# A change to a kernel

A Trainium2 kernel in Tile for eight cores. Each change is traced through the code before it is run; then its result is given, and at the end why.

## The inputs

From the reference program:

~~~python
kernel_name = 'mk_vit_tower_d1_tok_img2048_r4_2ebb69'
~~~

The reference program's inputs, by name, type and shape, before any split over the cores:

~~~text
x: bfloat16 [4, 1, 128, 128]
L0_tok_blocks: bfloat16 [512, 64]
L0_attn_w_qkv: bfloat16 [1536, 512]
L0_attn_w_proj: bfloat16 [512, 512]
L0_attn_b_proj: bfloat16 [512]
L0_ffn_up_weight: bfloat16 [2048, 512]
L0_ffn_down_weight: bfloat16 [512, 2048]
L0_ffn_up_scale: bfloat16 [2048]
L0_ffn_down_scale: bfloat16 [512]
L0_ffn_output_scale: bfloat16 [1]
~~~

## The kernel

This version passes the check below.

~~~python
import concourse.bass as bass
import concourse.tile as tile
from concourse import mybir
from concourse.libnrt import PhysicalAddress, get_dma_mask_from_physical, logical_to_physical_core_id
BF = mybir.dt.bfloat16
F32 = mybir.dt.float32
ALU = mybir.AluOpType
AF = mybir.ActivationFunctionType
AX = mybir.AxisListType
ET = mybir.EngineType
NODE = 128
TINY = 2.0 ** -126
HALF_SCALE = 2.0 ** 63
def input_shard_spec():
    return {
        "x": (("core_a", "hbm"), None, None, None),
        "L0_attn_w_proj": (None, ("core_b", "hbm")),
        "L0_ffn_up_weight": (("core_b", "hbm"), None),
        "L0_ffn_down_weight": (None, ("core_b", "hbm")),
        "L0_ffn_up_scale": (("core_b", "hbm"),),
    }
def phys_of(arm, r):
    lg = arm.logical - arm.logical % 8 + r
    return logical_to_physical_core_id(lg, arm.node_id_4, trn_type="TRN2")
def mask_to(arm, r):
    return get_dma_mask_from_physical(arm.pa.phys, phys_of(arm, r))
def dst(arm, r, ap, sem):
    pa = PhysicalAddress.from_phys(phys_of(arm, r))
    assert pa.rid == arm.pa.rid
    return bass.Dst(ap, rid=pa.rid, pnc=pa.pnc, write_sem=sem.sem)
def send(cc, arm, r, out_ap, in_ap, sem, loc):
    pa = PhysicalAddress.from_phys(phys_of(arm, r))
    assert pa.rid == arm.pa.rid
    cc.remote_dma(out_ap, in_ap, remote_sem=sem, pid=pa.pnc, routing_id=pa.rid, dma_engine_mask=mask_to(arm, r), local_sem=loc)
def n_engines(arm, src, d):
    return bin(get_dma_mask_from_physical(phys_of(arm, src), phys_of(arm, d))).count("1")
def kernel(tc, ins, outs):
    nc = tc.nc
    with tc.sbuf_pool(name="sb", bufs=1) as sb, tc.psum_pool(name="ps", bufs=1) as ps:
        atr = sb.tile([128, 2, 2, 128], BF, name="atr")
        yrecv = sb.tile([128, 512], BF, name="yrecv")
        fin = sb.tile([128, 2, 8, 256], BF, name="fin")
        wpr = sb.tile([128, 4, 513], BF, name="wpr")
        upr = sb.tile([128, 4, 512], BF, name="upr")
        dnr = sb.tile([128, 4, 512], BF, name="dnr")
        with tc.manual_schedule():
            with tc.collective(replica_groups=[list(range(8))],
                               shared_outs=[atr[:], yrecv[:], fin[:], wpr[:], upr[:], dnr[:]], sems=10) as cc:
                body(tc, nc, ins, outs, sb, ps, cc, atr, yrecv, fin, wpr, upr, dnr)
def body(tc, nc, ins, outs, sb, ps, cc, atr, yrecv, fin, wpr, upr, dnr):
    out = outs[0]
    x = ins["x"]
    blocks = ins["L0_tok_blocks"]
    w_qkv = ins["L0_attn_w_qkv"]
    w_proj = ins["L0_attn_w_proj"]
    b_proj = ins["L0_attn_b_proj"]
    up_w = ins["L0_ffn_up_weight"]
    down_w = ins["L0_ffn_down_weight"]
    up_s = ins["L0_ffn_up_scale"]
    down_s = ins["L0_ffn_down_scale"]
    out_s = ins["L0_ffn_output_scale"]
    mm, tp = nc.tensor.matmul, nc.tensor.transpose
    V, S, G = nc.vector, nc.scalar, nc.gpsimd
    s_at, s_y, s_f, s_wp, s_up, s_dn, s_loc = cc.sems[0:2], (cc.sems[2], cc.sems[9]), cc.sems[3:5], cc.sems[5], cc.sems[6], cc.sems[7], cc.sems[8]
    def arms():
        return tc.SwitchCoreId([ET.Pool], n=NODE)
    def trp(dt=BF):
        return ps.tile([128, 1024 if dt is BF else 512], dt, tag="tr", bufs=2, name="tr")
    sm = ps.tile([128, 512], F32, tag="sm", bufs=1, name="sm")
    def mmp():
        return ps.tile([128, 512], F32, tag="mm", bufs=5, name="mm")
    xj = sb.tile([16, 128, 8], BF, name="xj")
    b_nat = sb.tile([128, 4, 64], BF, name="b_nat")
    nc.sync.dma_start(out=b_nat[:], in_=blocks[:, :].rearrange("(c p) k -> p c k", p=128))
    S.dma_start(out=xj[:], in_=x[0, 0, :, :].rearrange("r (j b) -> j r b", b=8))
    pid = nc.sync.partition_id()
    own = nc.sync.snap((pid // 2) % 2)
    w_nat = sb.tile([128, 3, 2, 512], BF, name="w_nat")
    for s, o in ((0, 1), (1, 2), (2, 0)):
        nc.sync.dma_start(
            out=w_nat[:, s, :, :],
            in_=w_qkv[bass.ds(own * 256 + 512 * o, 256), :].rearrange("(b p) n -> p b n", p=128),
        )
    wp_nat = sb.tile([128, 4, 128], BF, name="wp_nat")
    nc.sync.dma_start(out=wp_nat[:], in_=w_proj[:, :].rearrange("(b p) e -> p b e", p=128))
    up_nat = sb.tile([128, 4, 512], BF, name="up_nat")
    dn_nat = sb.tile([128, 4, 512], BF, name="dn_nat")
    for k in range(2):
        nc.sync.dma_start(out=up_nat[:, 2 * k:2 * k + 2, :], in_=up_w[k * 256:(k + 1) * 256, :].rearrange("(b p) d -> p b d", p=128))
    for k in range(2):
        nc.sync.dma_start(out=dn_nat[:, 2 * k:2 * k + 2, :], in_=down_w[k * 256:(k + 1) * 256, :].rearrange("(b p) h -> p b h", p=128))
    eps5 = sb.tile([128, 1], F32, name="eps5")
    V.memset(eps5[:], 1e-5)
    ones = sb.tile([128, 256], BF, name="ones")
    V.memset(ones[:], 1.0)
    warm = sb.tile([128, 1], F32, name="warm")
    S.activation(warm[:], eps5[:], AF.Sqrt)
    wps = mmp()
    def heat(n, w=256):
        for i in range(n):
            mm(wps[0:64, 0:w], lhsT=ones[:, 0:64], rhs=ones[:, 0:w], start=True, stop=True)
    heat(8)
    identx = sb.tile([128, 129], BF, name="identx")
    def heat2(n, w=256):
        for i in range(n):
            mm(wps[64:66, 0:w], lhsT=ones[:, 0:2], rhs=ones[:, 0:w], start=True, stop=True)
    ident = identx[:, 0:128]
    V.memset(identx[:, 128:129], 1.0 / 512.0)
    G.memset(ident, 1.0)
    G.affine_select(out=ident, in_=ident, pattern=[[-1, 128]], compare_op=ALU.is_equal, fill=0.0, base=0, channel_multiplier=1)
    ones_m = sb.tile([128, 2], BF, name="ones_m")
    V.memset(ones_m[:], 1.0 / 512.0)
    uT = sb.tile([128, 256], BF, name="uT")
    V.memset(uT[64:128, :], 0.0)
    V.memset(uT[64:67, :], 1.0)
    bcT = sb.tile([128, 512], BF, name="bcT")
    V.memset(bcT[64:128, :], 0.0)
    c64 = sb.tile([128, 1], BF, name="c64")
    V.memset(c64[:], 1.0 / 64.0)
    usq_h = sb.tile([128, 128], BF, name="usq_h")
    nmh = sb.tile([128, 2], BF, name="nmh")
    V.memset(nmh[64:128, :], 0.0)
    bph = sb.tile([128, 2], BF, name="bph")
    V.memset(bph[:], 0.0)
    cs = sb.tile([66, 1], F32, name="cs")
    V.memset(cs[0:64, :], -1.0 / 32.0)
    V.memset(cs[64:66, :], 1.0)
    sgn = sb.tile([66, 2], F32, name="sgn")
    V.memset(sgn[64:66, 0:1], -1.0)
    V.memset(sgn[64:65, 0:1], 1.0)
    V.memset(sgn[64:66, 1:2], -1.0)
    V.memset(sgn[64:65, 1:2], 0.0)
    sqn = sb.tile([128, 4, 2], BF, name="sqn")
    mean_f = sb.tile([128, 1], F32, name="mean_f")
    V.memset(mean_f[:], 1.0 / 512.0)
    s1 = sb.tile([128, 2], F32, name="s1")
    v_ext = sb.tile([128, 2, 2, 129], BF, name="v_ext")
    pid_a = S.partition_id()
    own_a = S.snap((pid_a // 2) % 2)
    oth_a = S.snap(1 - own_a)
    bp = sb.tile([1, 512], BF, name="bp")
    G.dma_start(out=bp[:], in_=b_proj[:].rearrange("(o c) -> o c", o=1))
    sc_rows = sb.tile([8, 128], BF, name="sc_rows")
    G.dma_start(out=sc_rows[0:4, :], in_=up_s[:].rearrange("(r c) -> r c", c=128))
    G.dma_start(out=sc_rows[4:8, :], in_=down_s[:].rearrange("(r c) -> r c", c=128))
    os_b = sb.tile([128, 1], BF, name="os_b")
    G.dma_start(out=os_b[:], in_=out_s[:].partition_broadcast(128))
    mask = sb.tile([128, 4, 32], BF, name="mask")
    G.memset(mask[:], 1.0)
    G.affine_select(out=mask[:], in_=mask[:], pattern=[[-32, 4], [0, 32]], compare_op=ALU.is_ge, fill=0.0, base=0, channel_multiplier=1)
    G.affine_select(out=mask[:], in_=mask[:], pattern=[[32, 4], [0, 32]], compare_op=ALU.is_ge, fill=0.0, base=31, channel_multiplier=-1)
    bps = sb.tile([1, 1], F32, name="bps")
    bpc = sb.tile([1, 512], BF, name="bpc")
    bsq = sb.tile([128, 4, 64], F32, name="bsq")
    sqb = sb.tile([128, 4], F32, name="sqb")
    nm = sb.tile([66, 1], F32, name="nm")
    S.activation(bsq[:], b_nat[:], AF.Square, scale=0.125, accum_out=s1[:, 0:1])
    V.tensor_copy(s1[:, 1:2], s1[:, 0:1])
    V.tensor_reduce(sqb[:], bsq[:], axis=AX.X, op=ALU.add)
    p_b = [mmp(), mmp()]
    def pb(c):
        return p_b[c // 2][:, (c % 2) * 129:(c % 2) * 129 + 128]
    for c in range(4):
        mm(p_b[c // 2][0:64, (c % 2) * 129:(c % 2 + 1) * 129], lhsT=b_nat[:, c, :], rhs=identx[:], start=True, stop=True)
    nmt = sb.tile([64, 2], F32, name="nmt")
    nmj = sb.tile([64, 2, 2], F32, name="nmj")
    for k in range(2):
        S.activation(nmj[:, k, :], p_b[k][0:64, 128:258:129], AF.Copy, scale=1.0 / 32.0, accum_out=nmt[:, k:k + 1])
    heat(1, 128)
    mm(sm[64:66, 4:5], lhsT=s1[:], rhs=mean_f[:], start=True, stop=True)
    heat2(2)
    heat2(1, 240)
    V.tensor_copy(sqn[:, :, 0], sqb[:])
    r_a = sb.tile([66, 1], BF, name="r_a")
    V.tensor_scalar(r_a[64:66, :], sm[64:66, 4:5], sgn[64:66, 0:1], None, op0=ALU.mult)
    V.tensor_tensor(sqn[:, :, 1], sqb[:], sqn[:, :, 0], op=ALU.subtract)
    V.scalar_tensor_tensor(nm[64:66, :], sm[64:66, 4:5], sgn[64:66, 1:2], r_a[64:66, :], op0=ALU.mult, op1=ALU.subtract)
    V.tensor_tensor(nm[0:64, :], nmt[:, 0:1], nmt[:, 1:2], op=ALU.add)
    for c in (2, 3, 0, 1):
        mm(pb(c)[64:66, :], lhsT=sqn[:, c, :], rhs=ident, start=True, stop=True)
    p_u = trp()
    for i in range(8):
        tp(p_u[:, i * 16:(i + 1) * 16], xj[:, i * 16:(i + 1) * 16, :].rearrange("p a b -> p (a b)"), ident[0:16, 0:16])
    V.tensor_scalar(bcT[0:66, 256:512].rearrange("p (c k) -> p c k", c=2), p_b[1][0:66, 0:258].rearrange("p (c k) -> p c k", c=2)[:, :, 0:128],
                    cs[:], nm[:], op0=ALU.mult, op1=ALU.add)
    S.activation(bcT[0:66, 0:128], p_b[0][0:66, 0:128], AF.Identity, scale=cs[:], bias=nm[:])
    V.tensor_scalar(bcT[0:66, 128:256], p_b[0][0:66, 129:257], cs[:], nm[:], op0=ALU.mult, op1=ALU.add)
    uv = uT[0:64, :].rearrange("p (t i k j) -> p t i k j", t=2, k=2, j=16)
    for t, o in ((0, own_a), (1, oth_a)):
        for k in range(2):
            S.copy(uv[:, t, :, k, :], p_u[k * 64:(k + 1) * 64, bass.ds(o * 64, 64)].rearrange("p (i j) -> p i j", j=16))
    wT = sb.tile([128, 4, 768], BF, name="wT")
    def w_tp(s, p):
        for b in range(2):
            for c in range(4):
                tp(p[:, c * 256 + b * 128:c * 256 + (b + 1) * 128], w_nat[:, s, b, c * 128:(c + 1) * 128], ident)
        return p
    def w_ev(s, p):
        V.tensor_copy(wT[:, :, s * 256:(s + 1) * 256], p[:].rearrange("p (c o) -> p c o", c=4))
    xcT = sb.tile([128, 4, 256], BF, name="xcT")
    st1 = sb.tile([128, 6], F32, name="st1")
    mv1 = sb.tile([128, 2, 2], F32, name="mv1")
    hsq = sb.tile([128, 512], BF, name="hsq")
    ssq = sb.tile([128, 1], F32, name="ssq")
    sd1 = sb.tile([128, 2], F32, name="sd1")
    esd = sb.tile([128, 2], F32, name="esd")
    rstd1 = sb.tile([128, 2], F32, name="rstd1")
    wp_s = sb.tile([128, 1], F32, name="wp_s")
    wp_c = sb.tile([128, 513], BF, name="wp_c")
    os_f = sb.tile([128, 1], F32, name="os_f")
    usc = sb.tile([128, 4], F32, name="usc")
    dsc = sb.tile([128, 4], F32, name="dsc")
    usq = sb.tile([64, 128], F32, name="usq")
    bpj = sb.tile([1, 512], BF, name="bpj")
    k_sb = sb.tile([128, 2, 256], BF, name="k_sb")
    def clamp(w, k):
        h = w[:, :, k * 256:(k + 1) * 256]
        V.tensor_scalar(h, h, -TINY, TINY, op0=ALU.max, op1=ALU.min)
    S.activation(bpj[:], bp[:], AF.Copy, scale=-1.0 / 512.0, accum_out=bps[:])
    G.tensor_scalar(bpc[:], bp[:], bps[:], None, op0=ALU.add)
    pk = w_tp(0, trp())
    w_ev(0, pk)
    px = [mmp(), mmp()]
    for c in range(4):
        mm(px[c // 2][:, (c % 2) * 256:(c % 2 + 1) * 256], lhsT=bcT[:, c * 128:(c + 1) * 128], rhs=uT[:], start=True, stop=True)
    hc = [mmp(), mmp()]
    for t in range(2):
        mm(hc[t][:], lhsT=uT[:, t * 128:(t + 1) * 128], rhs=bcT[:], start=True, stop=True)
    S.copy(xcT[:, 0:2, :].rearrange("p c t -> p (c t)"), px[0][:])
    S.copy(xcT[:, 2:4, :].rearrange("p c t -> p (c t)"), px[1][:])
    S.activation(hsq[:], hc[1][:], AF.Square, accum_out=ssq[:])
    pv = w_tp(1, trp())
    nc.sync.dma_start(out=bcT[66:67, :], in_=bpc[:])
    V.bn_stats(st1[:], hc[0][:])
    V.bn_aggr(mv1[:, 0, :], st1[:])
    w_ev(1, pv)
    mm(sm[:, 8:16], lhsT=sc_rows[:], rhs=ident[0:8, 0:8], start=True, stop=True)
    p_wp = trp()
    for b in range(4):
        tp(p_wp[:, b * 128:(b + 1) * 128], wp_nat[:, b, :], ident)
    for b in range(4):
        mm(sm[:, 2:3], lhsT=wp_nat[:, b, :], rhs=ones_m[:, 0:1], start=(b == 0), stop=(b == 3))
    V.tensor_scalar(usc[:], sm[:, 8:12], HALF_SCALE, None, op0=ALU.mult)
    V.tensor_copy(os_f[:], os_b[:])
    V.tensor_scalar(dsc[:], sm[:, 12:16], os_f[:], HALF_SCALE, op0=ALU.mult, op1=ALU.mult)
    S.activation(sd1[:, 1:2], ssq[:], AF.Sqrt, bias=eps5[:], scale=1.0 / 512.0)
    S.activation(sd1[:, 0:1], mv1[:, 0, 1:2], AF.Sqrt, bias=eps5[:])
    V.reciprocal(rstd1[:], sd1[:])
    r2 = sb.tile([128, 2], F32, name="r2")
    V.tensor_tensor(r2[:], rstd1[:], rstd1[:], op=ALU.mult)
    diag_u = sb.tile([128, 4, 128], BF, name="diag_u")
    diag_d = sb.tile([128, 4, 128], BF, name="diag_d")
    for i in range(4):
        G.tensor_scalar(diag_u[:, i, :], ident, usc[:, i:i + 1], 1.0, op0=ALU.mult, op1=ALU.mult)
    def kv(t, h):
        p = mmp()
        for c in range(4):
            mm(p[:, 0:256], lhsT=xcT[:, c, t * 128:(t + 1) * 128], rhs=wT[:, c, h * 256:(h + 1) * 256], start=(c == 0), stop=(c == 3))
        if h == 0:
            S.activation(k_sb[:, t, :], p[:, 0:256], AF.Relu)
        return p
    kv(0, 0)
    pq = w_tp(2, ps.tile([128, 1024], BF, tag="mm", bufs=5, name="mm"))
    w_ev(2, pq)
    v0 = kv(0, 1)
    S.activation(wp_s[:], sm[:, 2:3], AF.Copy, scale=-1.0)
    S.activation(wp_c[:, 512:513], sm[:, 2:3], AF.Copy)
    S.activation(wp_c[:, 0:512], p_wp[:, 0:512], AF.Identity, bias=wp_s[:])
    S.activation(usq[:], uT[0:64, 0:128], AF.Square)
    for arm in arms():
        r = arm.logical % 8
        q = r & 3
        base = r & 4
        cc.remote_dma_fused([
            bass.RemoteDMATransfer(dma_engine_mask=0xFFFF, srcs=[bass.Src(wp_c[:])],
                                   dsts=[dst(arm, base + k, wpr[:, q ^ (k & 2), :], s_wp) for k in range(4)]),
        ], local_sem=s_loc)
    cc.wait_inc(s_wp, 64, acquire=[wpr[:]])
    G.tensor_scalar(esd[:], sd1[:], 1e-15, None, op0=ALU.mult)
    for g in range(2):
        G.tensor_copy(v_ext[:, :, g, 128], rstd1[:])
    for i in range(4):
        G.tensor_scalar(diag_d[:, i, :], ident, dsc[:, i:i + 1], 1.0, op0=ALU.mult, op1=ALU.mult)
    kv(1, 0)
    v1 = kv(1, 1)
    V.tensor_scalar(v_ext[:, 0, :, 0:128], v0[:, 0:256].rearrange("p (g e) -> p g e", g=2), r2[:, 0:1], None, op0=ALU.mult)
    S.activation(v_ext[:, 1, :, 0:128], v1[:, 0:256].rearrange("p (g e) -> p g e", g=2), AF.Copy, scale=r2[:, 1:2])
    clamp(up_nat, 0)
    clamp(up_nat, 1)
    qT = sb.tile([128, 2, 256], BF, name="qT")
    def q_mm(g):
        p = mmp()
        for c in range(4):
            mm(p[:, 0:256], lhsT=wT[:, c, 512 + g * 128:512 + (g + 1) * 128], rhs=xcT[:, c, :], start=(c == 0), stop=(c == 3))
        return p
    q0 = q_mm(0)
    up_o = sb.tile([128, 4, 512], BF, name="up_o")
    dn_o = sb.tile([128, 4, 512], BF, name="dn_o")
    def up_trans(c):
        p = trp(F32)
        for j in range(4):
            mm(p[:, j * 128:(j + 1) * 128], lhsT=up_nat[:, j, c * 128:(c + 1) * 128], rhs=diag_u[:, j, :], start=True, stop=True)
        return c, p
    def up_ev(cp):
        S.activation(up_o[:, cp[0], :], cp[1][:], AF.Copy, scale=HALF_SCALE)
    def dn_trans(j, eng):
        p = mmp() if j == 0 else trp(F32)
        for db in range(4):
            mm(p[:, db * 128:(db + 1) * 128], lhsT=dn_nat[:, db, j * 128:(j + 1) * 128], rhs=diag_d[:, db, :], start=True, stop=True)
        return j, p, eng
    def dn_ev(a):
        j, p, eng = a
        if eng is S:
            S.activation(dn_o[:, j, :], p[:], AF.Copy, scale=HALF_SCALE)
        else:
            V.tensor_scalar(dn_o[:, j, :], p[:], HALF_SCALE, None, op0=ALU.mult)
    def ffn_send(o, dr, sem):
        for arm in arms():
            r = arm.logical % 8
            send(cc, arm, r ^ 1, dr[:], o[:], sem, s_loc)
        cc.wait_inc(sem, 16, acquire=[dr[:]])
    ks4 = sb.tile([128, 2, 4], BF, name="ks4")
    vk = sb.tile([128, 2, 128], BF, name="vk")
    kv_ps = []
    for g in range(2):
        p = mmp()
        for t in range(2):
            mm(p[:, 0:129], lhsT=k_sb[:, t, g * 128:(g + 1) * 128], rhs=v_ext[:, t, g, :], start=(t == 0), stop=(t == 1))
        kv_ps.append(p)
    q1 = q_mm(1)
    for g, p in ((0, q0), (1, q1)):
        S.activation(qT[:, g, :], p[:, 0:256], AF.Relu)
    for g in range(2):
        V.tensor_scalar(ks4[:, g, :], mask[:, :, 0], kv_ps[g][:, 128:129], None, op0=ALU.mult)
    for g in range(2):
        V.tensor_tensor(vk[:, g, :], kv_ps[g][:, 0:128], mask[:].rearrange("p a b -> p (a b)"), op=ALU.mult)
    clamp(dn_nat, 0)
    u0 = up_trans(0)
    u1 = up_trans(1)
    up_ev(u0)
    at = sb.tile([128, 2, 2, 128], BF, name="at")
    for t in range(2):
        for g in range(2):
            mm(sm[:, 16 + t * 8 + g * 4:16 + t * 8 + g * 4 + 4], lhsT=qT[:, g, t * 128:(t + 1) * 128], rhs=ks4[:, g, :], start=True, stop=True)
    den = sb.tile([128, 16], F32, name="den")
    rec_f = sb.tile([128, 16], F32, name="rec_f")
    rec = sb.tile([128, 2, 2, 4, 32], BF, name="rec")
    V.tensor_tensor(den[:].rearrange("p (t h) -> p t h", t=2), sm[:, 16:32].rearrange("p (t h) -> p t h", t=2),
                    esd[:].unsqueeze(2).to_broadcast([128, 2, 8]), op=ALU.add)
    V.reciprocal(rec_f[:], den[:])
    for t in (1, 0):
        V.tensor_copy(rec[:, t, :, :, :].rearrange("p g h e -> p (g h) e"), rec_f[:, t * 8:(t + 1) * 8].unsqueeze(2).to_broadcast([128, 8, 32]))
    num = {}
    for t in (1, 0):
        p = mmp()
        for g in range(2):
            mm(p[:, g * 128:(g + 1) * 128], lhsT=vk[:, g, :], rhs=qT[:, g, t * 128:(t + 1) * 128], start=True, stop=True)
        num[t] = p
    at_f = sb.tile([128, 2, 256], F32, name="at_f")
    for t in (1, 0):
        S.copy(at_f[:, t, :], num[t][:, 0:256])
    up_ev(u1)
    u2 = up_trans(2)
    d0 = dn_trans(0, V)
    up_ev(u2)
    clamp(dn_nat, 1)
    for t in (1, 0):
        r_ps = mmp()
        for g in range(2):
            mm(r_ps[:, g * 128:(g + 1) * 128], lhsT=rec[:, t, g, :, :].rearrange("p h e -> p (h e)"), rhs=ident, start=True, stop=True)
        V.tensor_tensor(at[:, t, :, :].rearrange("p c t -> p (c t)"), r_ps[:, 0:256], at_f[:, t, :], op=ALU.mult)
        for arm in arms():
            r = arm.logical % 8
            send(cc, arm, r ^ 2, atr[:, 1 - t, :, :], at[:, t, :, :], s_at[1 - t], s_loc)
    for t in range(2):
        cc.wait_inc(s_at[t], 16, acquire=[atr[:, t, :, :]])
    V.tensor_copy(usq_h[0:64, :], usq[:])
    V.tensor_tensor(usq_h[64:128, :], usq[:], usq_h[0:64, :], op=ALU.subtract)
    V.tensor_scalar(nmh[0:66, 0:1], nm[:], -1.0, None, op0=ALU.mult)
    V.scalar_tensor_tensor(nmh[0:66, 1:2], nm[:], -1.0, nmh[0:66, 0:1], op0=ALU.mult, op1=ALU.subtract)
    V.tensor_scalar(bph[0:1, 0:1], bps[:], -1.0, None, op0=ALU.mult)
    V.scalar_tensor_tensor(bph[0:1, 1:2], bps[:], -1.0, bph[0:1, 0:1], op0=ALU.mult, op1=ALU.subtract)
    h1cT = sb.tile([128, 4, 256], BF, name="h1cT")
    hps = [mmp(), mmp()]
    def hreg(d):
        return hps[d // 2][:, (d % 2) * 256:(d % 2 + 1) * 256]
    for d in (2, 3):
        mm(sm[:, 48 + d:49 + d], lhsT=bpc[0:1, d * 128:(d + 1) * 128], rhs=ones[0:1, 0:1], start=True, stop=True)
    bpT = sb.tile([128, 2], F32, name="bpT")
    V.tensor_copy(bpT[:], sm[:, 50:52])
    for d in range(2):
        mm(hreg(d), lhsT=bcT[:, d * 128:(d + 1) * 128], rhs=uT[:], start=(d % 2 == 0), stop=False)
    up_ev(up_trans(3))
    dn_ev(d0)
    ffn_send(up_o, upr, s_up)
    for d in (2, 3, 0, 1):
        for c in range(2):
            mm(hreg(d), lhsT=wpr[:, c, d * 128:(d + 1) * 128], rhs=at[:, :, c, :], start=(d == 2 and c == 0), stop=False)
    dn_ev(dn_trans(1, S))
    for d in (2, 3, 0, 1):
        for c in range(2):
            mm(hreg(d), lhsT=wpr[:, 2 + c, d * 128:(d + 1) * 128], rhs=atr[:, :, c, :], start=False, stop=(c == 1 and d % 2 == 1))
    S.copy(h1cT[:, 0:2, :].rearrange("p c t -> p (c t)"), hps[0][:])
    for d in (2, 3):
        V.scalar_tensor_tensor(h1cT[:, d, :], hreg(d), bpT[:, d - 2:d - 1], xcT[:, d, :], op0=ALU.add, op1=ALU.add)
    dn_ev(dn_trans(2, V))
    dn_ev(dn_trans(3, S))
    ffn_send(dn_o, dnr, s_dn)
    st2 = sb.tile([128, 6], F32, name="st2")
    mv2 = sb.tile([128, 2], F32, name="mv2")
    sd2 = sb.tile([128, 1], F32, name="sd2")
    rstd2 = sb.tile([128, 1], F32, name="rstd2")
    h1 = sb.tile([128, 512], F32, name="h1")
    hT = sb.tile([128, 8, 256], BF, name="hT")
    def up_group(x_):
        for j in range(2):
            p = mmp()
            hj = (x_ % 2) * 2 + j
            for c in range(4):
                w = (up_o if x_ < 2 else upr)[:, c, hj * 128:(hj + 1) * 128]
                mm(p[:, 0:256], lhsT=w, rhs=h1cT[:, c, :], start=(c == 0), stop=(c == 3))
            d = hT[:, 2 * x_ + j, :]
            if j == 0:
                S.activation(d, p[:, 0:256], AF.Relu)
            else:
                V.tensor_scalar(d, p[:, 0:256], 0.0, None, op0=ALU.max)
    up_group(0)
    up_group(1)
    p_h = trp()
    for c in range(4):
        tp(p_h[:, c * 128:(c + 1) * 128], h1cT[:, c, 0:128], ident)
    V.bn_stats(st2[:], p_h[:, 0:512])
    V.bn_aggr(mv2[:], st2[:])
    mt = [(usq_h[:], c64[:]), (uT[:, 0:128], nmh[:, 0:1]), (uT[:, 0:128], nmh[:, 1:2]), (ones[:, 0:128], bph[:, 0:1]), (ones[:, 0:128], bph[:, 1:2])]
    mt += [(at[:, 0, c, :] if c < 2 else atr[:, 0, c - 2, :], wpr[:, c, 512:513]) for c in range(4)]
    for i, (a, b) in enumerate(mt):
        mm(sm[:, 40:41], lhsT=a, rhs=b, start=(i == 0), stop=(i == len(mt) - 1))
    m_s = sb.tile([128, 1], F32, name="m_s")
    V.tensor_copy(m_s[:], sm[:, 40:41])
    up_group(2)
    up_group(3)
    S.activation(h1[:], p_h[:, 0:512], AF.Identity, bias=m_s[:])
    S.activation(sd2[:], mv2[:, 1:2], AF.Sqrt, bias=eps5[:])
    V.reciprocal(rstd2[:], sd2[:])
    ysend = sb.tile([128, 512], BF, name="ysend")
    fsrc = sb.tile([128, 2, 256], BF, name="fsrc")
    def dw(hb):
        return (dn_o if hb < 4 else dnr)[:, hb % 4, :]
    def dn_mm(t, half, stop):
        p = mmp()
        for hb in range(8):
            mm(p[:, 0:256], lhsT=hT[:, hb, t * 128:(t + 1) * 128], rhs=dw(hb)[:, half * 256:(half + 1) * 256], start=(hb == 0), stop=(stop and hb == 7))
        return p
    for half in range(2):
        cols = slice(half * 256, (half + 1) * 256)
        p = dn_mm(1, half, True)
        S.copy(ysend[:, cols], p[:, 0:256])
        for arm in arms():
            r = arm.logical % 8
            send(cc, arm, r ^ 2, yrecv[:, cols], ysend[:, cols], s_y[half], s_loc)
        cc.wait_inc(s_y[half], 16, acquire=[yrecv[:, cols]])
    for half in range(2):
        cols = slice(half * 256, (half + 1) * 256)
        p = dn_mm(0, half, False)
        mm(p[:, 0:256], lhsT=ident, rhs=yrecv[:, cols], start=False, stop=True)
        V.scalar_tensor_tensor(fsrc[:, half, :], p[:, 0:256], rstd2[:], h1[:, cols], op0=ALU.mult, op1=ALU.add)
        for arm in arms():
            r = arm.logical % 8
            send(cc, arm, 0, fin[:, half, (r & 4) | ((r & 1) << 1) | ((r >> 1) & 1), :], fsrc[:, half, :], s_f[half], s_loc)
            if r == 0:
                cc.wait_inc(s_f[half], sum(n_engines(arm, q, 0) for q in range(8)), acquire=[fin[:, half, :, :]])
    for half in range(2):
        for arm in tc.SwitchCoreId([ET.SP], n=NODE):
            if arm.logical % 8 == 0:
                nc.sync.dma_start(out=out[:, :, half * 256:(half + 1) * 256].rearrange("b (t p) d -> p (b t) d", p=128), in_=fin[:, half, :, :])
    for arm in arms():
        r = arm.logical % 8
        cc.wait_inc(s_loc, 16 * 7 + 2 * n_engines(arm, r, 0),
                    acquire_for_writing=[wp_c[:], up_o[:], dn_o[:], at[:], ysend[:], fsrc[:]], block_collective=True)
~~~

## The check

Each version is built for the chip and then run in the instruction-level simulator with its race detector on. The run must end, and the outputs must be finite and agree with the reference within bounds. A version can fail by a data race, a semaphore race, a deadlock, NaN or inf, wrong values, a read of memory that it has not written, or a refusal by the build. The simulator fills memory that was never written with NaN and refuses most reads of bytes that still belong to an earlier tile. Tile gives a tile its slot at its first write; tiles of one tag take their slots in the order in which the code first writes them, while other ready work may be reordered; a deadlock over slots is found when the kernel is built.

## Change 1, to the kernel above

~~~diff
--- before.py
+++ after.py
@@ -157,34 +157,35 @@
     S.activation(bsq[:], b_nat[:], AF.Square, scale=0.125, accum_out=s1[:, 0:1])
     V.tensor_copy(s1[:, 1:2], s1[:, 0:1])
     V.tensor_reduce(sqb[:], bsq[:], axis=AX.X, op=ALU.add)
-    p_b = [mmp(), mmp()]
-    def pb(c):
-        return p_b[c // 2][:, (c % 2) * 129:(c % 2) * 129 + 128]
+    p_b = [mmp(), mmp(), mmp()]
+    def pb(c, w=128):
+        return p_b[min(c, 2)][:, (c // 3) * 129:(c // 3) * 129 + w]
     for c in range(4):
-        mm(p_b[c // 2][0:64, (c % 2) * 129:(c % 2 + 1) * 129], lhsT=b_nat[:, c, :], rhs=identx[:], start=True, stop=True)
-    nmt = sb.tile([64, 2], F32, name="nmt")
-    nmj = sb.tile([64, 2, 2], F32, name="nmj")
+        mm(pb(c, 129)[0:64, :], lhsT=b_nat[:, c, :], rhs=identx[:], start=True, stop=True)
+    nmt = sb.tile([64, 3], F32, name="nmt")
+    nmj = sb.tile([64, 4], F32, name="nmj")
+    S.activation(nmj[:, 0:2], p_b[2][0:64, 128:258:129], AF.Copy, scale=1.0 / 32.0, accum_out=nmt[:, 2:3])
     for k in range(2):
-        S.activation(nmj[:, k, :], p_b[k][0:64, 128:258:129], AF.Copy, scale=1.0 / 32.0, accum_out=nmt[:, k:k + 1])
+        S.activation(nmt[:, k:k + 1], p_b[k][0:64, 128:129], AF.Copy, scale=1.0 / 32.0)
     heat(1, 128)
     mm(sm[64:66, 4:5], lhsT=s1[:], rhs=mean_f[:], start=True, stop=True)
     heat2(2)
-    heat2(1, 240)
+    heat2(1, 128)
     V.tensor_copy(sqn[:, :, 0], sqb[:])
     r_a = sb.tile([66, 1], BF, name="r_a")
     V.tensor_scalar(r_a[64:66, :], sm[64:66, 4:5], sgn[64:66, 0:1], None, op0=ALU.mult)
     V.tensor_tensor(sqn[:, :, 1], sqb[:], sqn[:, :, 0], op=ALU.subtract)
     V.scalar_tensor_tensor(nm[64:66, :], sm[64:66, 4:5], sgn[64:66, 1:2], r_a[64:66, :], op0=ALU.mult, op1=ALU.subtract)
-    V.tensor_tensor(nm[0:64, :], nmt[:, 0:1], nmt[:, 1:2], op=ALU.add)
+    V.tensor_scalar(nm[0:64, :], nmt[:, 0:1], nmt[:, 1:2], nmt[:, 2:3], op0=ALU.add, op1=ALU.add)
     for c in (2, 3, 0, 1):
         mm(pb(c)[64:66, :], lhsT=sqn[:, c, :], rhs=ident, start=True, stop=True)
     p_u = trp()
     for i in range(8):
         tp(p_u[:, i * 16:(i + 1) * 16], xj[:, i * 16:(i + 1) * 16, :].rearrange("p a b -> p (a b)"), ident[0:16, 0:16])
-    V.tensor_scalar(bcT[0:66, 256:512].rearrange("p (c k) -> p c k", c=2), p_b[1][0:66, 0:258].rearrange("p (c k) -> p c k", c=2)[:, :, 0:128],
+    V.tensor_scalar(bcT[0:66, 256:512].rearrange("p (c k) -> p c k", c=2), p_b[2][0:66, 0:258].rearrange("p (c k) -> p c k", c=2)[:, :, 0:128],
                     cs[:], nm[:], op0=ALU.mult, op1=ALU.add)
     S.activation(bcT[0:66, 0:128], p_b[0][0:66, 0:128], AF.Identity, scale=cs[:], bias=nm[:])
-    V.tensor_scalar(bcT[0:66, 128:256], p_b[0][0:66, 129:257], cs[:], nm[:], op0=ALU.mult, op1=ALU.add)
+    V.tensor_scalar(bcT[0:66, 128:256], p_b[1][0:66, 0:128], cs[:], nm[:], op0=ALU.mult, op1=ALU.add)
     uv = uT[0:64, :].rearrange("p (t i k j) -> p t i k j", t=2, k=2, j=16)
     for t, o in ((0, own_a), (1, oth_a)):
         for k in range(2):
@@ -203,7 +204,6 @@
     hsq = sb.tile([128, 512], BF, name="hsq")
     ssq = sb.tile([128, 1], F32, name="ssq")
     sd1 = sb.tile([128, 2], F32, name="sd1")
-    esd = sb.tile([128, 2], F32, name="esd")
     rstd1 = sb.tile([128, 2], F32, name="rstd1")
     wp_s = sb.tile([128, 1], F32, name="wp_s")
     wp_c = sb.tile([128, 513], BF, name="wp_c")
@@ -276,9 +276,11 @@
                                    dsts=[dst(arm, base + k, wpr[:, q ^ (k & 2), :], s_wp) for k in range(4)]),
         ], local_sem=s_loc)
     cc.wait_inc(s_wp, 64, acquire=[wpr[:]])
-    G.tensor_scalar(esd[:], sd1[:], 1e-15, None, op0=ALU.mult)
     for g in range(2):
         G.tensor_copy(v_ext[:, :, g, 128], rstd1[:])
+    dg_e = sb.tile([128, 2, 128], BF, name="dg_e")
+    for t in (1, 0):
+        G.tensor_scalar(dg_e[:, t, :], ident, sd1[:, t:t + 1], 1e-15, op0=ALU.mult, op1=ALU.mult)
     for i in range(4):
         G.tensor_scalar(diag_d[:, i, :], ident, dsc[:, i:i + 1], 1.0, op0=ALU.mult, op1=ALU.mult)
     kv(1, 0)
@@ -339,17 +341,14 @@
     u1 = up_trans(1)
     up_ev(u0)
     at = sb.tile([128, 2, 2, 128], BF, name="at")
-    for t in range(2):
+    for t in (1, 0):
+        o = 16 + t * 8
+        mm(sm[:, o:o + 8], lhsT=dg_e[:, t, :], rhs=ones[:, 0:8], start=True, stop=False)
         for g in range(2):
-            mm(sm[:, 16 + t * 8 + g * 4:16 + t * 8 + g * 4 + 4], lhsT=qT[:, g, t * 128:(t + 1) * 128], rhs=ks4[:, g, :], start=True, stop=True)
-    den = sb.tile([128, 16], F32, name="den")
-    rec_f = sb.tile([128, 16], F32, name="rec_f")
-    rec = sb.tile([128, 2, 2, 4, 32], BF, name="rec")
-    V.tensor_tensor(den[:].rearrange("p (t h) -> p t h", t=2), sm[:, 16:32].rearrange("p (t h) -> p t h", t=2),
-                    esd[:].unsqueeze(2).to_broadcast([128, 2, 8]), op=ALU.add)
-    V.reciprocal(rec_f[:], den[:])
-    for t in (1, 0):
-        V.tensor_copy(rec[:, t, :, :, :].rearrange("p g h e -> p (g h) e"), rec_f[:, t * 8:(t + 1) * 8].unsqueeze(2).to_broadcast([128, 8, 32]))
+            mm(sm[:, o + g * 4:o + g * 4 + 4], lhsT=qT[:, g, t * 128:(t + 1) * 128], rhs=ks4[:, g, :], start=False, stop=(g == 1))
+    rec = sb.tile([128, 2, 2, 4], BF, name="rec")
+    with nc.allow_low_precision(reason="one bf16 rounding of the reciprocal"):
+        V.reciprocal(rec[:].rearrange("p t g h -> p (t g h)"), sm[:, 16:32])
     num = {}
     for t in (1, 0):
         p = mmp()
@@ -361,13 +360,12 @@
         S.copy(at_f[:, t, :], num[t][:, 0:256])
     up_ev(u1)
     u2 = up_trans(2)
-    d0 = dn_trans(0, V)
     up_ev(u2)
     clamp(dn_nat, 1)
     for t in (1, 0):
         r_ps = mmp()
         for g in range(2):
-            mm(r_ps[:, g * 128:(g + 1) * 128], lhsT=rec[:, t, g, :, :].rearrange("p h e -> p (h e)"), rhs=ident, start=True, stop=True)
+            mm(r_ps[:, g * 128:(g + 1) * 128], lhsT=rec[:, t, g, :].unsqueeze(2).to_broadcast([128, 4, 32]), rhs=ident, start=True, stop=True)
         V.tensor_tensor(at[:, t, :, :].rearrange("p c t -> p (c t)"), r_ps[:, 0:256], at_f[:, t, :], op=ALU.mult)
         for arm in arms():
             r = arm.logical % 8
@@ -381,17 +379,17 @@
     V.tensor_scalar(bph[0:1, 0:1], bps[:], -1.0, None, op0=ALU.mult)
     V.scalar_tensor_tensor(bph[0:1, 1:2], bps[:], -1.0, bph[0:1, 0:1], op0=ALU.mult, op1=ALU.subtract)
     h1cT = sb.tile([128, 4, 256], BF, name="h1cT")
-    hps = [mmp(), mmp()]
+    hps = [mmp(), mmp(), mmp()]
     def hreg(d):
-        return hps[d // 2][:, (d % 2) * 256:(d % 2 + 1) * 256]
+        return hps[min(d, 2)][:, (d // 3) * 256:(d // 3 + 1) * 256]
     for d in (2, 3):
         mm(sm[:, 48 + d:49 + d], lhsT=bpc[0:1, d * 128:(d + 1) * 128], rhs=ones[0:1, 0:1], start=True, stop=True)
     bpT = sb.tile([128, 2], F32, name="bpT")
     V.tensor_copy(bpT[:], sm[:, 50:52])
     for d in range(2):
-        mm(hreg(d), lhsT=bcT[:, d * 128:(d + 1) * 128], rhs=uT[:], start=(d % 2 == 0), stop=False)
+        mm(hreg(d), lhsT=bcT[:, d * 128:(d + 1) * 128], rhs=uT[:], start=True, stop=False)
     up_ev(up_trans(3))
-    dn_ev(d0)
+    dn_ev(dn_trans(0, V))
     ffn_send(up_o, upr, s_up)
     for d in (2, 3, 0, 1):
         for c in range(2):
@@ -399,8 +397,9 @@
     dn_ev(dn_trans(1, S))
     for d in (2, 3, 0, 1):
         for c in range(2):
-            mm(hreg(d), lhsT=wpr[:, 2 + c, d * 128:(d + 1) * 128], rhs=atr[:, :, c, :], start=False, stop=(c == 1 and d % 2 == 1))
-    S.copy(h1cT[:, 0:2, :].rearrange("p c t -> p (c t)"), hps[0][:])
+            mm(hreg(d), lhsT=wpr[:, 2 + c, d * 128:(d + 1) * 128], rhs=atr[:, :, c, :], start=False, stop=(c == 1 and d != 2))
+    for d in range(2):
+        S.copy(h1cT[:, d, :], hreg(d)[:, 0:256])
     for d in (2, 3):
         V.scalar_tensor_tensor(h1cT[:, d, :], hreg(d), bpT[:, d - 2:d - 1], xcT[:, d, :], op0=ALU.add, op1=ALU.add)
     dn_ev(dn_trans(2, V))
~~~

### Trace

1. The diff, in order.
 - `p_b` grows from two `mm` tiles to three; `pb(c, w)` has new indices.
 - `nmt` becomes [64,3] and `nmj` [64,4]; one accumulating ACTIVATE and two plain ones replace the loop.
 - The last `heat2` narrows to 128 columns.
 - `nm[0:64]` becomes a three-term sum; two `bcT` reads are re-indexed.
 - `esd` goes; `dg_e` [128,2,128] bf16 is written on GpSimd.
 - The denominator in `sm[:, 16:32]` gets a third matmul; `den`, `rec_f` and the expanded `rec` go; `rec` is now [128,2,2,4].
 - `d0` moves later; the lhsT of `r_ps` becomes a broadcast view.
 - `hps` grows to three tiles, with new flags and two `S.copy` evacuations.
 - No semaphore line changes.

2. Indices of `pb`: `min(c, 2)` and `(c // 3) * 129`. c=0 gives tile 0 column 0; c=1 tile 1 column 0; c=2 tile 2 column 0; c=3 tile 2 column 129. Width 129 puts the identity's extra column at 128, 128, 128 and 257. `p_b[2][0:64, 128:258:129]` names columns 128 and 257, the sums for c=2 and 3. The two single-column reads take c=0 and 1. `nmj[:, 0:2]` holds two elements, matching the input, and every `nmt` column is written before the sum. The `bcT` reads take tile 2 at 0:258, tile 0 at 0:128 and tile 1 at 0:128; partitions 0:64 come from the first loop and 64:66 from the second, so no unwritten byte is read.

3. Is `nm[0:64]` still the same number? Before, it added (c0+c1)/32 and (c2+c3)/32; now c0/32 + c1/32 + (c2+c3)/32. Both pointer scalars are fp32 [64,1] SBUF slices, so the same-dtype rule for two pointer scalars holds. Equal up to rounding.

4. Slots at the front. PSUM has 8 banks: `tr` 2, `sm` 1, `mm` 5. `wps` and three `p_b` tiles take four. `px[0]` takes the fifth; `px[1]` needs `wps`, whose last writer `heat2(1, 128)` precedes it on PE. `hc[0]` and `hc[1]` need `p_b` slots, freed by the three `bcT` evacuations, on which the `px` matmuls already depend. `kv(0, 0)` can take the third. `pq` can take a slot freed by `S.copy` of a `px` tile or by the `k_sb` activation; neither waits for `pq`. No cycle.

5. Slots in the middle. `q0`, two `kv_ps` and `q1` are four. `num[1]` takes the fifth, `num[0]` a slot freed by the `qT` activations. The two `r_ps` follow the `qT`, `ks4` and `vk` reads. With `d0` moved, the first writes afterwards run `hps[0]`, `hps[1]`, the `dn_trans(0, V)` tile, `hps[2]` (first written at d=2, c=0). At most four of these are live, while the `num` and `r_ps` tiles are freed by `S.copy(at_f...)` and the `at` multiply, both earlier on their engines. The `dn_trans` tile is freed by its own VectorE evacuation, which waits for no later PE work. `up_group` starts after the `h1cT` reads its matmuls need anyway. `tr` still carries `u0`, `u1`, `u2`, `u3` and then the later `dn_trans` tiles, each evacuated without waiting on a later transpose. This closes without a cycle.

6. Does the new `hreg` keep the accumulation flags right? d=0 and d=1 are in separate banks, so both need a start: `start=True` is now given to both. In `hps[2]`, d=2 c=0 starts and clears the bank's bits; d=3 c=0 has no start, finds clear bits in columns 256:512 and overwrites; later matmuls add. The Trainium skill's PSUM page gives this as the accepted idiom. Stops come at c==1 for d=3, 0 and 1. d=2 has no stop of its own, but the stop has no effect on the data and the later d=3 matmul ends the work in that bank. `S.copy` reads 256 written columns in each of tiles 0 and 1.

7. The denominator. t=1: `dg_e[:, 1, :]` against `ones[:, 0:8]` writes columns 24:32 with start; g=0 adds to 24:28, g=1 to 28:32. Then t=0 starts at 16:24. Its start clears bits for all of `sm`. Does that break t=1 or another group? t=1 has finished; `sm[:, 2:3]` ended its accumulation at b=3 long before, and clearing bits leaves data intact. Each output row is sd1[t]*1e-15 + q·ks, the old sum. bf16 has an fp32-sized exponent range, so 1e-15 does not vanish; rounding the guard term is harmless.

8. Who writes `dg_e` and `sd1`? Both `sd1` columns come from the two Sqrt activations before `V.reciprocal(rstd1...)`; `ident` is built early. The GpSimd operation has the same form as that of `diag_u`, with SBUF operands only, so no PSUM access from GpSimd. No line still reads `esd`, `den` or `rec_f`.

9. `V.reciprocal` reads one PSUM input and writes bf16 to SBUF, inside `nc.allow_low_precision(reason=...)`. The narrow-write rule concerns PSUM outputs, so it does not apply. Before, fp32 reciprocals were rounded to bf16 by the copy; the rounding is the same single one.

10. The broadcast lhsT `rec[:, t, g, :].unsqueeze(2).to_broadcast([128, 4, 32])`: steps 1 and 0, counts 4 and 32, 128 columns on 128 partitions. Column h*32+e reads rec[h], exactly the old expanded buffer. Is a zero step legal for stationary data? The Trainium skill describes operands as step/count pairs of up to four dimensions, and its fast-weight-load column-step range includes 0; chunks of 32 columns coincide with one h each. It does not state a rule on multi-dimensional stationary views by name. Nothing printed refuses it, though this stays the least certain operand.

11. Remote side: `s_loc` still counts seven 16s plus the two final sends; no send or wait moves, and `up_o`, `dn_o` and `at` are written before their sends. The later `d0` still reads `dn_nat` after `clamp(dn_nat, 0)`, the clamp of its columns.

12. Weighing: indices, flags, slots and numbers all close. The riskiest new access is the zero-step stationary view of `rec`, closed as far as possible by its 4 x 32 = 128 columns matching `r_ps[:, g * 128:(g + 1) * 128]`. The third `hps` tile is next, closed by the slot count of step 5. The forecast is a pass.

Verdict before the run: it passes the check (chance of passing: 84 in 100).

### Result

The version was refused by the build.

~~~text
AssertionError: matmul: the stationary operand (lhsT) lowers to [[16, 128], [1, 4], [0, 32]], which must be a [K, M] pattern with exactly one free dimension (got 3 dims including the partition dim); slice or rearrange lhsT so its free dims merge (the compiler back end: "RHS AP can only have one free dimension")
~~~

## Trying a fix

Step 10 named the operand, the view of `rec` with steps 1 and 0, but let it through on "Nothing printed refuses it". The message's `[16, 128], [1, 4], [0, 32]` is that view: two free dimensions that cannot merge, where `lhsT` may have one. A repair can store the repeats.

~~~diff
--- before.py
+++ after.py
@@ -347,7 +347,7 @@
         for g in range(2):
             mm(sm[:, o + g * 4:o + g * 4 + 4], lhsT=qT[:, g, t * 128:(t + 1) * 128], rhs=ks4[:, g, :], start=False, stop=(g == 1))
-    rec = sb.tile([128, 2, 2, 4], BF, name="rec")
+    rec = sb.tile([128, 2, 2, 4, 32], BF, name="rec")
     with nc.allow_low_precision(reason="one bf16 rounding of the reciprocal"):
-        V.reciprocal(rec[:].rearrange("p t g h -> p (t g h)"), sm[:, 16:32])
+        V.reciprocal(rec[:].rearrange("p t g h e -> p (t g h) e"), sm[:, 16:32].unsqueeze(2).to_broadcast([128, 16, 32]))
     num = {}
     for t in (1, 0):
@@ -366,5 +366,5 @@
         r_ps = mmp()
         for g in range(2):
-            mm(r_ps[:, g * 128:(g + 1) * 128], lhsT=rec[:, t, g, :].unsqueeze(2).to_broadcast([128, 4, 32]), rhs=ident, start=True, stop=True)
+            mm(r_ps[:, g * 128:(g + 1) * 128], lhsT=rec[:, t, g, :, :].rearrange("p h e -> p (h e)"), rhs=ident, start=True, stop=True)
         V.tensor_tensor(at[:, t, :, :].rearrange("p c t -> p (c t)"), r_ps[:, 0:256], at_f[:, t, :], op=ALU.mult)
         for arm in arms():
~~~

The repeats are now stored, so `p h e -> p (h e)` merges into one run of 128 elements, the form the passing kernel used. The reciprocal still rounds to bf16 once and needs no copy. New risks are its zero-step PSUM input with three dimensions, and a fault behind the refusal, such as the three `hps` tiles or the start flags. The new `rec` takes the SBUF that the old `rec` took. A pass is likely. Chance of passing: 86 in 100.

The patched version passed the check.

The run confirms that the stored repeats cure the fault and that `V.reciprocal` accepts the zero-step PSUM input; it was not run on a chip. It bears out the three `hps` tiles and the new start flags only as parts of the whole, since no run tested a hunk alone. Given up is the small `rec`: the reciprocal now writes 512 elements per partition where the change wrote 16. In bf16 that is 1,024 bytes, the size of the old `rec`, against 32, so the extra is 992 bytes. Storing the repeats is one repair and not a must: the message also offers to slice `lhsT`, which was not tried.

## Why change 1 failed

Two free dimensions with counts above 1 merge only where the outer step equals the inner step times the inner count; for the view that product is 0·32 = 0, while the outer step is 1. That lhsT must have one free dimension comes from the message. Before the change the expanded `rec` protected the matmul: there h has step 32 = 1·32, so h and e merge into 128 columns at step 1.

On a chip. The build refuses this version, so no program exists and nothing reaches a chip.

The trace in hindsight. Step 10 went wrong. It reached the right operand, wrote down "steps 1 and 0, counts 4 and 32", and asked whether a zero step is legal. The question that mattered was whether the two free dimensions merge into one, and its own numbers answer that.

It leaned on the Trainium skill's general operand description (the SBUF page's step/count pairs) and on the fast-weight-load step range. The message is narrower than the first for the stationary operand, and the second speaks of one step between columns. The step then closed on "Nothing printed refuses it", which is no evidence that the build accepts the view. Step 12 went wrong in the same way: that 4 x 32 = 128 columns match the output says nothing about the number of free dimensions.

The printed code gave a clue: the removed line filled an expanded `rec` by a copy, and the `r_ps` matmul rearranged it to "p (h e)" for lhsT, while a multi-dimensional `at[:, :, c, :]` appears as rhs. Steps 4 to 7, on slots and accumulation flags, are borne out at the build and in the simulator by the patched version, which keeps those lines; of the matmuls it changes only the lhsT of `r_ps`.

To carry over. Where a change replaces an expanded buffer by a broadcast view as a matmul's lhsT, write out its step and count pairs and check that the free dimensions with a count above 1 merge into one: they do not where an outer step differs from the next inner step times its count.
